# A change to a kernel

A Trainium2 kernel in raw Bass. Each change is traced through the code before it is run; then its result is given, and at the end why.

## The inputs

From the reference program:

~~~python
kernel_name = 'mk_adaln_d1_jaxref_r8_e9b776'
~~~

The reference program's inputs, by name, type and shape:

~~~text
L0_attn_x: float32 [4, 1024, 128]
L0_attn_W_up: float32 [128, 128]
L0_attn_W_v: float32 [128, 128]
L0_attn_W_proj: float32 [128, 128]
L0_attn_identity: float32 [128]
L0_attn_W_scan_raw: float32 [128, 128]
L0_ffn_gate_w: float32 [128, 8]
L0_ffn_w1: float32 [8, 128, 512]
L0_ffn_w2: float32 [8, 512, 128]
L0_c: float32 [4, 128]
L0_wmod: float32 [128, 768]
~~~

## The kernel

This version passes the check below. Parts that the changes do not touch are left out, as marked.

~~~python
from contextlib import ExitStack
import concourse.bass as bass
from concourse import mybir
F32 = mybir.dt.float32
I32 = mybir.dt.int32
ALU = mybir.AluOpType
ACT = mybir.ActivationFunctionType
AX = mybir.AxisListType.X
P = 128
LANES = 4
GROW, GROW_STEPS = (3.4445, -4.7750, 2.0315), 11
POLISH, POLISH_STEPS = (1.875, -1.25, 0.375), 3
POLAR_STEPS = GROW_STEPS + POLISH_STEPS
def adaln_block(nc, x, W_up, W_v, W_proj, identity, W_scan_raw, gate_w, w1, w2, c, wmod, out):
    B, T, C = x.shape
    E, _, F = w1.shape
    J = T // P
    HD = C // LANES
    KEYS = LANES - 1
    FC = F // P
    SCALE = float(HD) ** -0.5
    LEVELS = T.bit_length() - 1
    SPLIT = 2
    STEPS_BESIDE, STEPS_AFTER = 3, 2
    SCATTERS = 4
    assert C == P and J == 8
    SLOTS = 2 * J
    PAIRS = B // 2
    BLOCKS = 2 * SLOTS + E - 1
    MOST = 2 * P * J // P
    CHUNK = 8
    CHUNKS = -(-BLOCKS // CHUNK)
    ZERO_ROWS = 13
    assert BLOCKS % ZERO_ROWS == 0
    order = [(b, n) for pair in range(0, B, 2) for n in range(LEVELS) for b in (pair, pair + 1)]
    SA, CA, GA, SB, CB, GB = range(6)
    with ExitStack() as ctx:
        def sb(name, shape, dt=F32):
            return ctx.enter_context(nc.sbuf_tensor(name, shape, dt))
        def ps(name, shape):
            return ctx.enter_context(nc.psum_tensor(name, shape, F32))
        def sem(name):
            return ctx.enter_context(nc.semaphore(name))
        eye = sb("eye", [P, P])
# ... lines 45 to 55 left out
        ct_silu = sb("ct_silu", [P, B])
        mod = sb("mod", [P, B, 6, C])
        ident_row = sb("ident_row", [P // 2, C])
        ident = sb("ident", [P // 2, J, C])
        lane_sq = sb("lane_sq", [P, J, LANES])
        early_first = sb("early_first", [P, E])
        gram = sb("gram", [P, P])
# ... lines 63 to 70 left out
        q_sb = sb("q_sb", [P, B, J, C])
        v_sb = sb("v_sb", [P, B, J, C])
# ... lines 73 to 77 left out
        terms = sb("terms", [P, J, LANES, KEYS, HD])
# ... lines 79 to 94 left out
        newton = sb("newton", [P, 2, J, LANES])
        root = sb("root", [P, 2, J, LANES])
        sign, size = z[:, 0, 0:B], z[:, 0, B:2 * B]
        zeros = terms[:].rearrange("p j l m d -> p (j l m d)")[:, 0:ZERO_ROWS * C]
        h_t = sb("h_t", [P, J * P])
        stat = sb("stat", [P, B, 8, J])
        logit = sb("logit", [P, 2, SLOTS, E])
        top = sb("top", [P, 2, SLOTS])
        is_top = sb("is_top", [P, 2, SLOTS, E])
        first = sb("first", [P, 2, SLOTS])
        choice = sb("choice", [P, 2, E, SLOTS])
        chosen = sb("chosen", [P, E, SLOTS])
        second = sb("second", [P, 3, SLOTS])
        weight = sb("weight", [P, PAIRS, 2, SLOTS])
        w_out = sb("w_out", [P, B, C])
        upper = sb("upper", [P, P])
        none = sb("none", [P, P])
# ... lines 112 to 119 left out
        over = sb("over", [P, E, MOST])
# ... lines 121 to 127 left out
        row = sb("row", [P, PAIRS, 2, SLOTS], I32)
        passed = sb("passed", [1, BLOCKS, E - 1])
        expert_f = sb("expert_f", [1, BLOCKS])
        expert_of = sb("expert_of", [1, PAIRS, BLOCKS], I32)
        rows_sb = sb("rows_sb", [P, 2, CHUNK, C])
        rows_t = sb("rows_t", [P, 2, P])
        hid = sb("hid", [P, 2, F])
        hid_t = sb("hid_t", [P, 2, FC, P])
        sorted_h = [nc.dram_tensor(f"sorted_h{i}", (BLOCKS * P, C), F32).ap() for i in range(PAIRS)]
        sorted_y = [nc.dram_tensor(f"sorted_y{i}", (BLOCKS * P, C), F32).ap() for i in range(PAIRS)]
        ps_t = ps("ps_t", [P, J * P])
        ps_v = ps("ps_v", [P, J * P])
        ps_h = ps("ps_h", [P, 2, 512])
        ps_y = ps("ps_y", [P, 2, 512])
        weights_in, polar_in, mod_in, x_in, ident_in, experts_in = (
            sem(n) for n in ("weights_in", "polar_in", "mod_in", "x_in", "ident_in", "experts_in"))
        consts = sem("consts")
        dve_const = sem("dve_const")
        ident_ready = sem("ident_ready")
        wt_done, wt_copied = sem("wt_done"), sem("wt_copied")
        silu_exp, silu_ready = sem("silu_exp"), sem("silu_ready")
        mod_done, mod_copied, mod_ready = sem("mod_done"), sem("mod_copied"), sem("mod_ready")
# ... lines 150 to 155 left out
        rows_t_full, rows_t_ready, hid_full, hid_ready = (
            sem("rows_t_full"), sem("rows_t_ready"), sem("hid_full"), sem("hid_ready"))
        hid_t_full, hid_t_ready, y_full, y_ready = (
            sem("hid_t_full"), sem("hid_t_ready"), sem("y_full"), sem("y_ready"))
        zeros_ready, zeroed = sem("zeros_ready"), sem("zeroed")
        rows_in, rows_out = [sem("rows_in0"), sem("rows_in1")], [sem("rows_out0"), sem("rows_out1")]
        scattered = [sem(f"scattered{i}") for i in range(PAIRS)]
        gathered = [sem(f"gathered{b}") for b in range(B)]
        centred_ready, sq_ready, var_ready, var_ln, var_exp, h_ready = (
            sem("centred_ready"), sem("sq_ready"), sem("var_ready"), sem("var_ln"), sem("var_exp"), sem("h_ready"))
        left_in = [sem("left_in0"), sem("left_in1")]
# ... lines 167 to 172 left out
            sem("arg_ready"), sem("guess_ready"), sem("scaled_ready"), sem("half_ready"), sem("state_ready"))
        w_out_ready, qv_ready, scaled2_ready, h2_ready = (
            sem("w_out_ready"), sem("qv_ready"), sem("scaled2_ready"), sem("h2_ready"))
        lead_ready, second_exp, chosen_ready, place_ready = (
            sem("lead_ready"), sem("second_exp"), sem("chosen_ready"), sem("place_ready"))
        final_ready, stored = sem("final_ready"), sem("stored")
        dve_done, act_done, pool_done = sem("dve_done"), sem("act_done"), sem("pool_done")
        T_EARLY, V_EARLY = 3, 2
# ... lines 181 to 185 left out
        def put(position, *item):
            beside.setdefault(position, []).append(item)
        for pair in range(PAIRS):
# ... lines 189 to 221 left out
            else:
                put(at + 5, "scatter", pair, 0, 2 * SLOTS)
                load_at = at + 6
            put(load_at, "load", pair * CHUNKS)
            put(load_at, "load", pair * CHUNKS + 1)
            if pair == 0:
                position = load_at
        last_stage = len(order) - 1
        here = 0
        for i in range(BLOCKS + 3):
            put(position, "step", 0, i)
            here += 1
            if here == (STEPS_BESIDE if position <= last_stage else STEPS_AFTER) and position < load_at - 1:
                position, here = position + 1, 0
        last = load_at
        for i in range(BLOCKS + 3):
            put(last, "step", 1, i)
        for pair in range(PAIRS):
            for b in (2 * pair, 2 * pair + 1):
                put(last + 1 + b, "gather", b)
                put(last + 1 + b, "final", b)
        positions = max(beside) + 1
        h_users = [(("h", b), ("q", b)) for b in range(B)]
        for n in range(positions):
# ... lines 246 to 256 left out
        def run_beside(n, does):
            for kind, *of in beside.get(n, ()):
                if kind in does:
                    does[kind](*of)
        def centre_step(b):
            return 3 * b if b else 0
        def variance_step(b):
            return 3 * b + 1 if b else 1
# ... lines 265 to 268 left out
        LEFT_DMAS = 3
        def left_count(b, level):
            return 16 * LEFT_DMAS * sum(bb % 2 == b % 2 for bb, _ in order[:order.index((b, level)) + 1])
        block = ctx.enter_context(nc.Block())
        @block.sync
        def _(sp):
            sp.dma_start(scan_raw[:], W_scan_raw).then_inc(polar_in, 16)
            sp.dma_start(wmod_sb, wmod).then_inc(mod_in, 16)
            for b in range(B):
                sp.dma_start(x_sb[:, b], x[b].rearrange("(p j) c -> p j c", j=J)).then_inc(x_in, 16)
            sp.dma_start(w1_sb[:], w1.rearrange("e c f -> c e f")).then_inc(experts_in, 16)
            sp.dma_start(w2_sb[:], w2.rearrange("e (k p) c -> p e k c", p=P)).then_inc(experts_in, 16)
            sp.wait_ge(zeros_ready, 1)
            for pair in range(PAIRS):
                for a in range(BLOCKS // ZERO_ROWS):
                    sp.dma_start(sorted_h[pair].rearrange("(p a) c -> p (a c)", p=P)
                                 [:, a * ZERO_ROWS * C:(a + 1) * ZERO_ROWS * C], zeros).then_inc(zeroed, 16)
            sp.wait_ge(ident_ready, 1)
            for n, (b, level) in enumerate(order):
                d = 1 << level
                dst, src, mid = left[:, b % 2], q_sb[:, b], J // 2
                if level == 0:
                    sp.wait_ge(v_free, v_use["q", b] + 1)
                    if b >= 2:
                        sp.wait_ge(state_ready, order.index((b - 2, LEVELS - 1)) + 1)
                if d < J:
                    if level > 0:
                        sp.wait_ge(state_ready, order.index((b, level - 1)) + 1)
                    sp.dma_start(dst[:, d:J], src[:, 0:J - d]).then_inc(left_in[b % 2], 16)
                    sp.dma_start(dst[1:P, 0:d], src[0:P - 1, J - d:J]).then_inc(left_in[b % 2], 16)
                    sp.dma_start(dst[0:1, 0:d], ident[0:1, 0:d]).then_inc(left_in[b % 2], 16)
                else:
                    a = d // J
                    sp.wait_ge(half_ready, order.index((b, level - 1)) + 1)
                    sp.dma_start(dst[a:P, 0:mid], src[0:P - a, 0:mid]).then_inc(left_in[b % 2], 16)
                    sp.wait_ge(state_ready, order.index((b, level - 1)) + 1)
                    sp.dma_start(dst[a:P, mid:J], src[0:P - a, mid:J]).then_inc(left_in[b % 2], 16)
                    sp.dma_start(dst[0:a], ident[0:a]).then_inc(left_in[b % 2], 16)
            for b in range(B):
                sp.wait_ge(final_ready, b + 1)
                sp.dma_start(out[b].rearrange("(p j) c -> p j c", j=J), x_sb[:, b]).then_inc(stored, 16)
            sp.wait_ge(stored, 16 * B)
        @block.gpsimd
        def _(pool):
            nc.gpsimd.memset(eye[:], 0.0).then_inc(pool_done, 1)
            pool.wait_ge(pool_done, 1)
            nc.gpsimd.affine_select(out=eye[:], in_=eye[:], compare_op=ALU.not_equal, fill=1.0, base=0,
                                    pattern=[[-1, P]], channel_multiplier=1).then_inc(consts, 1)
            nc.gpsimd.memset(zeros, 0.0).then_inc(zeros_ready, 1)
            nc.gpsimd.memset(upper[:], 0.0).then_inc(pool_done, 1)
            pool.wait_ge(pool_done, 2)
            nc.gpsimd.affine_select(out=upper[:], in_=upper[:], compare_op=ALU.is_ge, fill=1.0, base=0,
                                    pattern=[[-1, P]], channel_multiplier=1).then_inc(consts, 1)
            nc.gpsimd.iota(many_i[:], [[P, MOST]], base=0, channel_multiplier=0).then_inc(consts, 1)
            nc.gpsimd.iota(block_no_i[:], [[1, BLOCKS]], base=0, channel_multiplier=0).then_inc(consts, 1)
            pool.wait_ge(ident_in, 16)
            nc.gpsimd.tensor_copy(ident[:], ident_row[:].rearrange("p (j c) -> p j c", j=1)
                                  .to_broadcast([P // 2, J, C])).then_inc(ident_ready, 1)
            tt = nc.gpsimd.tensor_tensor
            def differences(n):
                b, level = order[n]
                if level == 0:
                    pool.wait_ge(v_free, v_use["q", b] + 1)
                else:
                    pool.wait_ge(state_ready, order.index((b, level - 1)) + 1)
                if n >= 1:
                    pool.wait_ge(own_prod, n)
                    pool.wait_ge(pool_prod, 2 * n)
                q4 = q_sb[:, b].rearrange("p j (l d) -> p j l d", l=LANES)
                tt(keys[:], q4[:, :, 1:LANES, :], q4[:, :, 0:1, :].to_broadcast([P, J, KEYS, HD]),
                   ALU.subtract).then_inc(keys_ready, 1)
            def products(n):
                b, level = order[n]
                s = b % 2
                pool.wait_ge(left_in[s], left_count(b, level))
                for half in range(2):
                    at = slice(half * J // 2, (half + 1) * J // 2)
                    tt(both[:, s, at], q_sb[:, b, at], left[:, s, at], ALU.add).then_inc(both_ready, 1)
                pool.wait_ge(keys_ready, n + 1)
                if n >= 1:
                    pool.wait_ge(summed, 2 * n)
                l4 = left[:, s].rearrange("p j (l d) -> p j l d", l=LANES)
                tt(prod[:, J // 2:, SPLIT - 1], l4[:, J // 2:, SPLIT - 1:SPLIT, :].to_broadcast([P, J // 2, KEYS, HD]),
                   keys[:, J // 2:], ALU.mult).then_inc(pool_prod, 1)
                for l in range(SPLIT, LANES):
                    last = tt(prod[:, :, l], l4[:, :, l:l + 1, :].to_broadcast([P, J, KEYS, HD]), keys[:], ALU.mult)
                last.then_inc(pool_prod, 1)
            def add_terms(n):
                s = order[n][0] % 2
                pool.wait_ge(terms_ready, n + 1)
                tt(z[:, s].rearrange("p j (l d) -> p j l d", l=LANES), terms[:, :, :, 0], terms[:, :, :, 1],
                   ALU.add).then_inc(pool_sum, 1)
            def finish(n):
                b, level = order[n]
                s = b % 2
                pool.wait_ge(scaled_ready, n + 1)
                for half, ready in ((0, half_ready), (1, state_ready)):
                    at = slice(half * J // 2, (half + 1) * J // 2)
                    tt(q_sb[:, b, at], left[:, s, at], z[:, s, at], ALU.add).then_inc(ready, 1)
            def qv(b):
                pool.wait_ge(state_ready, order.index((b, LEVELS - 1)) + 1)
                tt(q_sb[:, b], q_sb[:, b], v_sb[:, b], ALU.mult).then_inc(qv_ready, 1)
            def shift(b):
                pool.wait_ge(scaled2_ready, b + 1)
                tt(q_sb[:, b], v_sb[:, b], mod[:, b, SB:SB + 1, :].to_broadcast([P, J, C]), ALU.add).then_inc(h2_ready, 1)
            def scatter(pair, start, end):
                if start == 0:
                    pool.wait_ge(place_ready, pair + 1)
                    pool.wait_ge(zeroed, 16 * PAIRS * (BLOCKS // ZERO_ROWS))
                for n in range(start, end):
                    k, i = divmod(n, SLOTS)
                    nc.gpsimd.indirect_dma_start(
                        out=sorted_h[pair], out_offset=bass.IndirectOffsetOnAxis(ap=row[:, pair, k, i:i + 1], axis=0),
                        in_=q_sb[:, 2 * pair + i // J, i % J, :], in_offset=None,
                        bounds_check=BLOCKS * P - 1).then_inc(scattered[pair], 16)
            def gather(b):
                pair = b // 2
                for a in range(2):
                    pool.wait_ge(rows_out[a], 16 * ((CHUNKS * (pair + 1) + 1 - a) // 2))
                for k, dst in ((0, v_sb), (1, q_sb)):
                    for j in range(J):
                        i = (b % 2) * J + j
                        nc.gpsimd.indirect_dma_start(
                            out=dst[:, b, j, :], out_offset=None, in_=sorted_y[pair],
                            in_offset=bass.IndirectOffsetOnAxis(ap=row[:, pair, k, i:i + 1], axis=0),
                            bounds_check=BLOCKS * P - 1).then_inc(gathered[b], 16)
            differences(0)
            products(0)
            differences(1)
            for n in range(positions):
                if n < len(order):
                    add_terms(n)
                    if n + 1 < len(order):
                        products(n + 1)
                    run_beside(n, {"scatter_early": scatter})
                    finish(n)
                    if n + 2 < len(order):
                        differences(n + 2)
                run_beside(n, {"scatter": scatter, "gather": gather, "shift": shift, "qv": qv})
        @block.scalar
        def _(act):
            act.dma_start(ct[:], c.rearrange("b c -> c b"), allow_slow_non_contiguous=True).then_inc(mod_in, 16)
# ... lines 411 to 488 left out
            def square_out(n):
                s = order[n][0] % 2
                act.wait_ge(z_ready, n + 1)
                nc.scalar.activation(z_sq[:, s], z[:, s], ACT.Square, scale=float(HD) ** -0.5).then_inc(zsq_ready, 1)
# ... lines 493 to 510 left out
            def count(pair):
                act.wait_ge(v_full, v_use["count", pair] + 1)
                nc.scalar.activation(counts[:].rearrange("p a n -> p (a n)"), ps_v[:, 0:2 * E * SLOTS],
                                     ACT.Copy).then_inc(v_free, 1)
            def chunk(dram, q):
                first = (q % CHUNKS) * CHUNK
                n = min(CHUNK, BLOCKS - first)
                return (dram[q // CHUNKS][first * P:(first + n) * P].rearrange("(k p) c -> p k c", p=P),
                        rows_sb[:, q % 2, 0:n])
            def load(q):
                if q >= 2:
                    act.wait_ge(rows_out[q % 2], 16 * (q // 2))
                if q % CHUNKS < 2:
                    act.wait_ge(scattered[q // CHUNKS], 16 * 2 * SLOTS)
                src, dst = chunk(sorted_h, q)
                act.dma_start(dst, src).then_inc(rows_in[q % 2], 16)
            def store(q):
                dst, src = chunk(sorted_y, q)
                act.dma_start(dst, src).then_inc(rows_out[q % 2], 16)
            def expert_step(pair, i):
                g = pair * BLOCKS + i
                if i < BLOCKS:
                    act.wait_ge(rows_t_full, g + 1)
                    if g >= 2:
                        act.wait_ge(hid_full, g - 1)
                    nc.scalar.activation(rows_t[:, g % 2], ps_y[:, 0, 0:P], ACT.Copy).then_inc(rows_t_ready, 1)
                if 0 <= i - 1 < BLOCKS:
                    act.wait_ge(hid_full, g)
                    if g >= 3:
                        act.wait_ge(hid_t_full, g - 2)
                    nc.scalar.activation(hid[:, (g - 1) % 2], ps_h[:, 0], ACT.Gelu).then_inc(hid_ready, 1)
                if 0 <= i - 2 < BLOCKS:
                    act.wait_ge(hid_t_full, g - 1)
                    if g >= 4:
                        act.wait_ge(y_full, g - 3)
                    nc.scalar.activation(hid_t[:, g % 2].rearrange("p f t -> p (f t)"), ps_h[:, 1],
                                         ACT.Copy).then_inc(hid_t_ready, 1)
                if 0 <= i - 3 < BLOCKS:
                    act.wait_ge(y_full, g - 2)
                    c, k = divmod(i - 3, CHUNK)
                    q = pair * CHUNKS + c
                    nc.scalar.activation(rows_sb[:, q % 2, k], ps_y[:, 1, 0:C], ACT.Copy).then_inc(y_ready, 1)
                    if k == CHUNK - 1 or i - 3 == BLOCKS - 1:
                        act.wait_ge(y_ready, g - 2)
                        store(q)
                c, k = divmod(i, CHUNK)
                if k == 5 and 2 <= c + 1 < CHUNKS:
                    load(pair * CHUNKS + c + 1)
            for n in range(positions):
                if n == len(order):
                    square_out(n - 1)
# ... lines 562 to 581 left out
        def _(pe):
            def transposes(src, key, ready=None):
                pe.wait_ge(t_free, t_use[key])
                for half in range(2):
                    if ready is not None:
                        pe.wait_ge(*ready[half])
                    for j in range(half * J // 2, (half + 1) * J // 2):
                        last = nc.tensor.transpose(ps_t[:, j * P:(j + 1) * P], src[:, j], eye[:])
                    last.then_inc(t_full, 1)
            def products(src_t, rhs, key, width, t_key):
                pe.wait_ge(v_free, v_use[key])
                for j in range(J):
                    if j % (J // 2) == 0:
                        pe.wait_ge(t_free, t_use[t_key] + j // (J // 2) + 1)
                    last = nc.tensor.matmul(ps_v[:, j * width:(j + 1) * width], src_t[:, j * P:(j + 1) * P], rhs,
                                            start=True, stop=True)
                last.then_inc(v_full, 1)
# ... lines 599 to 664 left out
                products(h_t, w_out[:, b], ("proj", b), C, ("qv", b))
            def gate_products(b):
                pe.wait_ge(h2_ready, b + 1)
                transposes(q_sb[:, b], ("h2", b))
                products(h_t, gate[:], ("gate", b), E, ("h2", b))
            def count(pair):
                pe.wait_ge(chosen_ready, pair + 1)
                pe.wait_ge(v_free, v_use["count", pair])
                each = chosen[:].rearrange("p e i -> p (e i)")
                nc.tensor.matmul(ps_v[:, 0:E * SLOTS], upper[:], each, start=True, stop=True)
                nc.tensor.matmul(ps_v[:, E * SLOTS:2 * E * SLOTS], ones[:], each, start=True,
                                 stop=True).then_inc(v_full, 1)
            def expert(pair, i):
                return nc.tensor.value_load(expert_of[0:1, pair, i:i + 1], min_val=0, max_val=E - 1)
            def expert_step(pair, i):
                g = pair * BLOCKS + i
                if i < BLOCKS:
                    c, k = divmod(i, CHUNK)
                    q = pair * CHUNKS + c
                    if k == 0:
                        pe.wait_ge(rows_in[q % 2], 16 * (q // 2 + 1))
                    if i == 0:
                        pe.wait_ge(place_ready, pair + 1)
                        pe.wait_ge(experts_in, 32)
                    if g >= 1:
                        pe.wait_ge(rows_t_ready, g)
                    nc.tensor.transpose(ps_y[:, 0, 0:P], rows_sb[:, q % 2, k], eye[:]).then_inc(rows_t_full, 1)
                if 0 <= i - 1 < BLOCKS:
                    e = expert(pair, i - 1)
                    pe.wait_ge(rows_t_ready, g)
                    if g >= 2:
                        pe.wait_ge(hid_ready, g - 1)
                    nc.tensor.matmul(ps_h[:, 0], rows_t[:, (g - 1) % 2], w1_sb[:, bass.ds(e, 1), :]
                                     .rearrange("p a f -> p (a f)"), start=True, stop=True).then_inc(hid_full, 1)
                if 0 <= i - 2 < BLOCKS:
                    pe.wait_ge(hid_ready, g - 1)
                    if g >= 3:
                        pe.wait_ge(hid_t_ready, g - 2)
                    for f in range(FC):
                        last = nc.tensor.transpose(ps_h[:, 1, f * P:(f + 1) * P], hid[:, g % 2, f * P:(f + 1) * P],
                                                   eye[:])
                    last.then_inc(hid_t_full, 1)
                if 0 <= i - 3 < BLOCKS:
                    e = expert(pair, i - 3)
                    pe.wait_ge(hid_t_ready, g - 2)
                    if g >= 4:
                        pe.wait_ge(y_ready, g - 3)
                    for f in range(FC):
                        last = nc.tensor.matmul(ps_y[:, 1, 0:C], hid_t[:, (g - 3) % 2, f],
                                                w2_sb[:, bass.ds(e, 1), f, :].rearrange("p a c -> p (a c)"),
                                                start=(f == 0), stop=(f == FC - 1))
                    last.then_inc(y_full, 1)
# ... lines 717 to 723 left out
        def _(dve):
            count = [0]
            def step(ins):
                ins.then_inc(dve_done, 1)
                count[0] += 1
                return count[0]
            def after(n):
                dve.wait_ge(dve_done, n)
# ... lines 732 to 756 left out
            def rows(b, m):
                return mod[:, b, m:m + 1, :].to_broadcast([P, J, C])
            def per_token(a):
                return a.rearrange("p (j c) -> p j c", c=1).to_broadcast([P, J, C])
# ... lines 761 to 793 left out
            def gate_rows():
                for m in (GA, GB):
                    n = step(ts(sign, mod[:, :, m], 0.0, 2.0, ALU.is_ge, ALU.mult))
                    n = step(stt(out=size, in0=mod[:, :, m], scalar=-1.0, in1=mod[:, :, m], op0=ALU.mult, op1=ALU.max))
                    after(n)
                    n = step(ts(size, size, 0.25, None, ALU.max))
                    after(n)
                    n = step(stt(out=mod[:, :, m], in0=sign, scalar=-1.0, in1=size, op0=ALU.add, op1=ALU.mult))
                    after(n)
# ... lines 803 to 832 left out
            gate_rows()
            dve.wait_ge(t_free, 3)
            tt(w_out[:], mod[:, :, GA], w_t[:, 2:3].to_broadcast([P, B, C]), ALU.mult).then_inc(w_out_ready, 1)
            dve.wait_ge(zeroed, 16 * PAIRS * (BLOCKS // ZERO_ROWS))
            def scores(n):
                b, level = order[n]
                s = b % 2
                dve.wait_ge(keys_ready, n + 1)
                dve.wait_ge(left_in[s], left_count(b, level))
                l4 = left[:, s].rearrange("p j (l d) -> p j l d", l=LANES)
                for l in range(SPLIT):
                    h = J // 2 if l == SPLIT - 1 else J
                    last = tt(prod[:, 0:h, l], l4[:, 0:h, l:l + 1, :].to_broadcast([P, h, KEYS, HD]), keys[:, 0:h],
                              ALU.mult)
                last.then_inc(own_prod, 1)
# ... lines 848 to 937 left out
            def weigh(pair):
                dve.wait_ge(second_exp, pair + 1)
                k = step(ts(second[:, 2], second[:, 1], 1.0, None, ALU.add))
                after(k)
                k = step(nc.vector.reciprocal(weight[:, pair, 0], second[:, 2]))
                after(k)
                after(step(tt(weight[:, pair, 1], second[:, 1], weight[:, pair, 0], ALU.mult)))
            def place_rows(pair):
                dve.wait_ge(v_free, v_use["count", pair] + 1)
                k = step(nc.vector.tensor_tensor_scan(run_total[:], counts[:, 1], none[:, 0:E * SLOTS], 0.0, ALU.add,
                                                      ALU.add))
                after(k)
                by_slot = run_total[:].rearrange("p (e i) -> p e i", e=E)
                k = step(nc.vector.tensor_copy(expert_end[:, 1:], by_slot[:, :, SLOTS - 1]))
                flat = place[:].rearrange("p e i -> p (e i)")
                m = step(tt(flat, run_total[:], counts[:, 1], ALU.subtract))
                after(k)
                k = step(tt(expert_count[:], expert_end[:, 1:], expert_end[:, 0:E], ALU.subtract))
                after(m)
                step(tt(flat, flat, counts[:, 0], ALU.add))
                after(k)
                k = step(tt(over[:], expert_count[:].rearrange("p (e n) -> p e n", n=1).to_broadcast([P, E, MOST]),
                            many[:].rearrange("p (e n) -> p e n", e=1).to_broadcast([P, E, MOST]), ALU.is_gt))
                after(k)
                k = step(nc.vector.tensor_reduce(blocks_of[:], over[:], AX, ALU.add))
                after(k)
                k = step(nc.vector.tensor_tensor_scan(blocks_end[:], blocks_of[:], none[:, 0:E], 0.0, ALU.add, ALU.add))
                after(k)
                k = step(tt(blocks_start[:], blocks_end[:], blocks_of[:], ALU.subtract))
                m = step(tt(passed[:], block_no[:].rearrange("p (n e) -> p n e", e=1).to_broadcast([1, BLOCKS, E - 1]),
                            blocks_end[0:1, 0:E - 1].rearrange("p (n e) -> p n e", n=1)
                            .to_broadcast([1, BLOCKS, E - 1]), ALU.is_ge))
                after(k)
                k = step(stt(out=pad[:], in0=blocks_start[:], scalar=float(P), in1=expert_end[:, 0:E], op0=ALU.mult,
                             op1=ALU.subtract))
                after(m)
                m = step(nc.vector.tensor_reduce(expert_f[:], passed[:], AX, ALU.add))
                after(k)
                k = step(tt(place[:], place[:], pad[:].rearrange("p (e i) -> p e i", i=1)
                            .to_broadcast([P, E, SLOTS]), ALU.add))
                after(m)
                step(nc.vector.tensor_copy(expert_of[:, pair], expert_f[:]))
                after(k)
                k = step(tt(masked[:], choice[:], place[:].rearrange("p (a e) i -> p a e i", a=1)
                            .to_broadcast([P, 2, E, SLOTS]), ALU.mult))
                after(k)
                k = step(nc.vector.tensor_reduce(row_f[:], masked[:].rearrange("p a e i -> p a i e"), AX, ALU.add))
                after(k)
                nc.vector.tensor_copy(row[:, pair], row_f[:]).then_inc(place_ready, 1)
            def final(b):
                dve.wait_ge(gathered[b], 16 * 2 * J)
                step(tt(v_sb[:, b], v_sb[:, b], per_token(weight[:, b // 2, 0, b % 2 * J:(b % 2 + 1) * J]), ALU.mult))
                k = step(tt(q_sb[:, b], q_sb[:, b], per_token(weight[:, b // 2, 1, b % 2 * J:(b % 2 + 1) * J]), ALU.mult))
                after(k)
                k = step(tt(v_sb[:, b], v_sb[:, b], q_sb[:, b], ALU.add))
                after(k)
                k = step(tt(v_sb[:, b], v_sb[:, b], rows(b, GB), ALU.mult))
                after(k)
                tt(x_sb[:, b], v_sb[:, b], x_sb[:, b], ALU.add).then_inc(final_ready, 1)
# ... lines 997 to 1015 left out
_INS = ['L0_attn_x', 'L0_attn_W_up', 'L0_attn_W_v', 'L0_attn_W_proj', 'L0_attn_identity', 'L0_attn_W_scan_raw',
        'L0_ffn_gate_w', 'L0_ffn_w1', 'L0_ffn_w2', 'L0_c', 'L0_wmod']
_OUTS = [((4, 1024, 128), 'float32')]
def kernel(**inputs):
# ... lines 1020 to 1025 left out
    for name in _INS:
        a = _np.ascontiguousarray(inputs[name])
        arrays[f"in_{name}_dram"] = a
        args.append(nc.dram_tensor(f"in_{name}_dram", a.shape, _mybir.dt.from_np(a.dtype), kind="ExternalInput").ap())
    for i, (shape, dtype) in enumerate(_OUTS):
        dt = _mybir.dt.from_np(_np.dtype(dtype))
        args.append(nc.dram_tensor(f"out_{i}_dram", shape, dt, kind="ExternalOutput").ap())
# ... lines 1033 to 1037 left out
~~~

## The check

Each version is built for the chip and then run in the instruction-level simulator with its race detector on. The run must end, and the outputs must be finite and agree with the reference within bounds. A version can fail by a data race, a semaphore race, a deadlock, NaN or inf, wrong values, a read of memory that it has not written, or a refusal by the build. The simulator fills memory that was never written with NaN and refuses most reads of bytes that still belong to an earlier tile. The race detector takes semaphore waits and drains, with what follows from them, as order. Queue order serves between TensorE's matmuls and transposes, except in the row-tile case below; on another engine it does not order a compute instruction's write after an earlier compute instruction's read, whatever the distance. It also counts as data races, when nothing orders them, two engines on one PSUM bank and 32-partition quadrant, reads included; two matmuls from different row tiles of one tiling mode into one bank and quadrant; and two Pool instructions in which different Q7 cores both read or both write the same 16 partitions, the cores being counted from each operand's start partition. A wait on an engine's compute instruction covers its earlier compute instructions. Most reads of SBUF or PSUM bytes last written under another tensor's name are refused, padding included.

## Change 1, to the kernel above

~~~diff
--- before.py
+++ after.py
@@ -28,8 +28,10 @@
     PAIRS = B // 2
     BLOCKS = 2 * SLOTS + E - 1
     MOST = 2 * P * J // P
-    CHUNK = 8
+    CHUNK, BUFFERS = 4, 4
     CHUNKS = -(-BLOCKS // CHUNK)
+    WIDE = C + 2
+    BACK_ROWS = 2 * SLOTS * P
     ZERO_ROWS = 13
     assert BLOCKS % ZERO_ROWS == 0
     order = [(b, n) for pair in range(0, B, 2) for n in range(LEVELS) for b in (pair, pair + 1)]
@@ -56,7 +58,7 @@
         ct_silu = sb("ct_silu", [P, B])
         mod = sb("mod", [P, B, 6, C])
         ident_row = sb("ident_row", [P // 2, C])
-        ident = sb("ident", [P // 2, J, C])
+        ident = ident_row[:].rearrange("p (j c) -> p j c", j=1).to_broadcast([P // 2, J, C])
         lane_sq = sb("lane_sq", [P, J, LANES])
         early_first = sb("early_first", [P, E])
         gram = sb("gram", [P, P])
@@ -95,7 +97,8 @@
         newton = sb("newton", [P, 2, J, LANES])
         root = sb("root", [P, 2, J, LANES])
         sign, size = z[:, 0, 0:B], z[:, 0, B:2 * B]
-        zeros = terms[:].rearrange("p j l m d -> p (j l m d)")[:, 0:ZERO_ROWS * C]
+        empty = terms[:].rearrange("p j l m d -> p (j l m d)")[:, 0:ZERO_ROWS * WIDE].rearrange(
+            "p (a c) -> p a c", c=WIDE)
         h_t = sb("h_t", [P, J * P])
         stat = sb("stat", [P, B, 8, J])
         logit = sb("logit", [P, 2, SLOTS, E])
@@ -105,7 +108,6 @@
         choice = sb("choice", [P, 2, E, SLOTS])
         chosen = sb("chosen", [P, E, SLOTS])
         second = sb("second", [P, 3, SLOTS])
-        weight = sb("weight", [P, PAIRS, 2, SLOTS])
         w_out = sb("w_out", [P, B, C])
         upper = sb("upper", [P, P])
         none = sb("none", [P, P])
@@ -129,12 +131,17 @@
         passed = sb("passed", [1, BLOCKS, E - 1])
         expert_f = sb("expert_f", [1, BLOCKS])
         expert_of = sb("expert_of", [1, PAIRS, BLOCKS], I32)
-        rows_sb = sb("rows_sb", [P, 2, CHUNK, C])
+        rows_sb = sb("rows_sb", [P, BUFFERS, CHUNK, WIDE])
+        back_row = sb("back_row", [P, BUFFERS, CHUNK], I32)
         rows_t = sb("rows_t", [P, 2, P])
         hid = sb("hid", [P, 2, F])
         hid_t = sb("hid_t", [P, 2, FC, P])
-        sorted_h = [nc.dram_tensor(f"sorted_h{i}", (BLOCKS * P, C), F32).ap() for i in range(PAIRS)]
-        sorted_y = [nc.dram_tensor(f"sorted_y{i}", (BLOCKS * P, C), F32).ap() for i in range(PAIRS)]
+        sorted_h = [nc.dram_tensor(f"sorted_h{i}", (BLOCKS * P, WIDE), F32).ap() for i in range(PAIRS)]
+        back_y = [nc.dram_tensor(f"back_y{i}", (BACK_ROWS + P, C), F32).ap() for i in range(PAIRS)]
+        h2 = sb("h2", [P, SLOTS, WIDE])
+        tags = sb("tags", [P, 2, SLOTS, 2])
+        tag_i = sb("tag_i", [P, 2, SLOTS], I32)
+        spare_i = sb("spare_i", [P, ZERO_ROWS], I32)
         ps_t = ps("ps_t", [P, J * P])
         ps_v = ps("ps_v", [P, J * P])
         ps_h = ps("ps_h", [P, 2, 512])
@@ -143,7 +150,6 @@
             sem(n) for n in ("weights_in", "polar_in", "mod_in", "x_in", "ident_in", "experts_in"))
         consts = sem("consts")
         dve_const = sem("dve_const")
-        ident_ready = sem("ident_ready")
         wt_done, wt_copied = sem("wt_done"), sem("wt_copied")
         silu_exp, silu_ready = sem("silu_exp"), sem("silu_ready")
         mod_done, mod_copied, mod_ready = sem("mod_done"), sem("mod_copied"), sem("mod_ready")
@@ -157,10 +163,11 @@
             sem("rows_t_full"), sem("rows_t_ready"), sem("hid_full"), sem("hid_ready"))
         hid_t_full, hid_t_ready, y_full, y_ready = (
             sem("hid_t_full"), sem("hid_t_ready"), sem("y_full"), sem("y_ready"))
-        zeros_ready, zeroed = sem("zeros_ready"), sem("zeroed")
-        rows_in, rows_out = [sem("rows_in0"), sem("rows_in1")], [sem("rows_out0"), sem("rows_out1")]
-        scattered = [sem(f"scattered{i}") for i in range(PAIRS)]
-        gathered = [sem(f"gathered{b}") for b in range(B)]
+        empty_ready, emptied, tagged = sem("empty_ready"), sem("emptied"), sem("tagged")
+        rows_in = [sem(f"rows_in{i}") for i in range(BUFFERS)]
+        rows_back = [sem(f"rows_back{i}") for i in range(BUFFERS)]
+        scattered = [sem(f"scattered{b}") for b in range(B)]
+        back_in = [sem(f"back_in{b}") for b in range(B)]
         centred_ready, sq_ready, var_ready, var_ln, var_exp, h_ready = (
             sem("centred_ready"), sem("sq_ready"), sem("var_ready"), sem("var_ln"), sem("var_exp"), sem("h_ready"))
         left_in = [sem("left_in0"), sem("left_in1")]
@@ -173,8 +180,9 @@
             sem("arg_ready"), sem("guess_ready"), sem("scaled_ready"), sem("half_ready"), sem("state_ready"))
         w_out_ready, qv_ready, scaled2_ready, h2_ready = (
             sem("w_out_ready"), sem("qv_ready"), sem("scaled2_ready"), sem("h2_ready"))
-        lead_ready, second_exp, chosen_ready, place_ready = (
-            sem("lead_ready"), sem("second_exp"), sem("chosen_ready"), sem("place_ready"))
+        lead_ready, second_exp, chosen_ready, place_ready, weight_ready, back_row_ready = (
+            sem("lead_ready"), sem("second_exp"), sem("chosen_ready"), sem("place_ready"), sem("weight_ready"),
+            sem("back_row_ready"))
         final_ready, stored = sem("final_ready"), sem("stored")
         dve_done, act_done, pool_done = sem("dve_done"), sem("act_done"), sem("pool_done")
         T_EARLY, V_EARLY = 3, 2
@@ -222,24 +230,26 @@
             else:
                 put(at + 5, "scatter", pair, 0, 2 * SLOTS)
                 load_at = at + 6
-            put(load_at, "load", pair * CHUNKS)
-            put(load_at, "load", pair * CHUNKS + 1)
+            for q in range(pair * CHUNKS, pair * CHUNKS + BUFFERS):
+                put(load_at, "load", q)
             if pair == 0:
                 position = load_at
         last_stage = len(order) - 1
+        def put_step(position, pair, i, here):
+            put(position, "step", pair, i)
+            if i >= 3:
+                put(position, "back_early" if here < 2 and position <= last_stage else "back", pair, i - 3)
         here = 0
         for i in range(BLOCKS + 3):
-            put(position, "step", 0, i)
+            put_step(position, 0, i, here)
             here += 1
-            if here == (STEPS_BESIDE if position <= last_stage else STEPS_AFTER) and position < load_at - 1:
+            while here >= (STEPS_BESIDE if position <= last_stage else STEPS_AFTER) and position < load_at - 1:
                 position, here = position + 1, 0
         last = load_at
         for i in range(BLOCKS + 3):
-            put(last, "step", 1, i)
-        for pair in range(PAIRS):
-            for b in (2 * pair, 2 * pair + 1):
-                put(last + 1 + b, "gather", b)
-                put(last + 1 + b, "final", b)
+            put_step(last, 1, i, i)
+        for b in range(B):
+            put(last + (0 if b < 2 else 1), "final", b)
         positions = max(beside) + 1
         h_users = [(("h", b), ("q", b)) for b in range(B)]
         for n in range(positions):
@@ -269,6 +279,13 @@
         LEFT_DMAS = 3
         def left_count(b, level):
             return 16 * LEFT_DMAS * sum(bb % 2 == b % 2 for bb, _ in order[:order.index((b, level)) + 1])
+        def chunk_blocks(q):
+            return min(CHUNK, BLOCKS - q % CHUNKS * CHUNK)
+        def back_count(q):
+            return 16 * sum(chunk_blocks(r) for r in range(q % BUFFERS, q + 1, BUFFERS))
+        def in_chunk(pair, i):
+            q = pair * CHUNKS + i // CHUNK
+            return q, q % BUFFERS, i % CHUNK
         block = ctx.enter_context(nc.Block())
         @block.sync
         def _(sp):
@@ -278,12 +295,12 @@
                 sp.dma_start(x_sb[:, b], x[b].rearrange("(p j) c -> p j c", j=J)).then_inc(x_in, 16)
             sp.dma_start(w1_sb[:], w1.rearrange("e c f -> c e f")).then_inc(experts_in, 16)
             sp.dma_start(w2_sb[:], w2.rearrange("e (k p) c -> p e k c", p=P)).then_inc(experts_in, 16)
-            sp.wait_ge(zeros_ready, 1)
+            sp.wait_ge(empty_ready, 1)
             for pair in range(PAIRS):
                 for a in range(BLOCKS // ZERO_ROWS):
-                    sp.dma_start(sorted_h[pair].rearrange("(p a) c -> p (a c)", p=P)
-                                 [:, a * ZERO_ROWS * C:(a + 1) * ZERO_ROWS * C], zeros).then_inc(zeroed, 16)
-            sp.wait_ge(ident_ready, 1)
+                    sp.dma_start(sorted_h[pair].rearrange("(a p) c -> p a c", p=P)
+                                 [:, a * ZERO_ROWS:(a + 1) * ZERO_ROWS], empty).then_inc(emptied, 16)
+            sp.wait_ge(ident_in, 16)
             for n, (b, level) in enumerate(order):
                 d = 1 << level
                 dst, src, mid = left[:, b % 2], q_sb[:, b], J // 2
@@ -305,6 +322,14 @@
                     sp.dma_start(dst[a:P, mid:J], src[0:P - a, mid:J]).then_inc(left_in[b % 2], 16)
                     sp.dma_start(dst[0:a], ident[0:a]).then_inc(left_in[b % 2], 16)
             for b in range(B):
+                if b % 2 == 0:
+                    for q in range((b // 2 + 1) * CHUNKS - BUFFERS, (b // 2 + 1) * CHUNKS):
+                        sp.wait_ge(rows_back[q % BUFFERS], back_count(q))
+                for k, dst in enumerate((v_sb, q_sb)):
+                    start = (b % 2 * 2 + k) * J * P
+                    sp.dma_start(dst[:, b], back_y[b // 2][start:start + J * P]
+                                 .rearrange("(p j) c -> p j c", j=J)).then_inc(back_in[b], 16)
+            for b in range(B):
                 sp.wait_ge(final_ready, b + 1)
                 sp.dma_start(out[b].rearrange("(p j) c -> p j c", j=J), x_sb[:, b]).then_inc(stored, 16)
             sp.wait_ge(stored, 16 * B)
@@ -314,16 +339,20 @@
             pool.wait_ge(pool_done, 1)
             nc.gpsimd.affine_select(out=eye[:], in_=eye[:], compare_op=ALU.not_equal, fill=1.0, base=0,
                                     pattern=[[-1, P]], channel_multiplier=1).then_inc(consts, 1)
-            nc.gpsimd.memset(zeros, 0.0).then_inc(zeros_ready, 1)
+            nc.gpsimd.memset(empty, 0.0).then_inc(tagged, 1)
+            nc.gpsimd.iota(spare_i[:], [[0, ZERO_ROWS]], base=BACK_ROWS, channel_multiplier=1).then_inc(tagged, 1)
+            for k in range(2):
+                nc.gpsimd.iota(tag_i[:, k], [[2 * J * P, 2], [1, J]], base=k * J * P,
+                               channel_multiplier=J).then_inc(tagged, 1)
+            pool.wait_ge(tagged, 4)
+            nc.gpsimd.tensor_copy(empty[:, :, C], spare_i[:]).then_inc(empty_ready, 1)
+            nc.gpsimd.tensor_copy(tags[:, :, :, 0], tag_i[:]).then_inc(tagged, 1)
             nc.gpsimd.memset(upper[:], 0.0).then_inc(pool_done, 1)
             pool.wait_ge(pool_done, 2)
             nc.gpsimd.affine_select(out=upper[:], in_=upper[:], compare_op=ALU.is_ge, fill=1.0, base=0,
                                     pattern=[[-1, P]], channel_multiplier=1).then_inc(consts, 1)
             nc.gpsimd.iota(many_i[:], [[P, MOST]], base=0, channel_multiplier=0).then_inc(consts, 1)
             nc.gpsimd.iota(block_no_i[:], [[1, BLOCKS]], base=0, channel_multiplier=0).then_inc(consts, 1)
-            pool.wait_ge(ident_in, 16)
-            nc.gpsimd.tensor_copy(ident[:], ident_row[:].rearrange("p (j c) -> p j c", j=1)
-                                  .to_broadcast([P // 2, J, C])).then_inc(ident_ready, 1)
             tt = nc.gpsimd.tensor_tensor
             def differences(n):
                 b, level = order[n]
@@ -369,29 +398,42 @@
                 pool.wait_ge(state_ready, order.index((b, LEVELS - 1)) + 1)
                 tt(q_sb[:, b], q_sb[:, b], v_sb[:, b], ALU.mult).then_inc(qv_ready, 1)
             def shift(b):
+                s = b % 2
                 pool.wait_ge(scaled2_ready, b + 1)
-                tt(q_sb[:, b], v_sb[:, b], mod[:, b, SB:SB + 1, :].to_broadcast([P, J, C]), ALU.add).then_inc(h2_ready, 1)
+                if b >= 2:
+                    pool.wait_ge(scattered[b - 2], 16 * 2 * J)
+                tt(h2[:, s * J:(s + 1) * J, 0:C], v_sb[:, b], mod[:, b, SB:SB + 1, :].to_broadcast([P, J, C]),
+                   ALU.add).then_inc(h2_ready, 1)
+            tag_count = [5]
             def scatter(pair, start, end):
                 if start == 0:
                     pool.wait_ge(place_ready, pair + 1)
-                    pool.wait_ge(zeroed, 16 * PAIRS * (BLOCKS // ZERO_ROWS))
+                    pool.wait_ge(weight_ready, pair + 1)
+                    pool.wait_ge(emptied, 16 * PAIRS * (BLOCKS // ZERO_ROWS))
                 for n in range(start, end):
                     k, i = divmod(n, SLOTS)
+                    b = 2 * pair + i // J
+                    if i % J == 0:
+                        if k == 1:
+                            pool.wait_ge(scattered[b], 16 * J)
+                        nc.gpsimd.tensor_copy(h2[:, i:i + J, C:], tags[:, k, i:i + J]).then_inc(tagged, 1)
+                        tag_count[0] += 1
+                        pool.wait_ge(tagged, tag_count[0])
                     nc.gpsimd.indirect_dma_start(
                         out=sorted_h[pair], out_offset=bass.IndirectOffsetOnAxis(ap=row[:, pair, k, i:i + 1], axis=0),
-                        in_=q_sb[:, 2 * pair + i // J, i % J, :], in_offset=None,
-                        bounds_check=BLOCKS * P - 1).then_inc(scattered[pair], 16)
-            def gather(b):
-                pair = b // 2
-                for a in range(2):
-                    pool.wait_ge(rows_out[a], 16 * ((CHUNKS * (pair + 1) + 1 - a) // 2))
-                for k, dst in ((0, v_sb), (1, q_sb)):
-                    for j in range(J):
-                        i = (b % 2) * J + j
-                        nc.gpsimd.indirect_dma_start(
-                            out=dst[:, b, j, :], out_offset=None, in_=sorted_y[pair],
-                            in_offset=bass.IndirectOffsetOnAxis(ap=row[:, pair, k, i:i + 1], axis=0),
-                            bounds_check=BLOCKS * P - 1).then_inc(gathered[b], 16)
+                        in_=h2[:, i, :], in_offset=None, bounds_check=BLOCKS * P - 1).then_inc(scattered[b], 16)
+            def back(pair, i):
+                q, buf, k = in_chunk(pair, i)
+                n = chunk_blocks(q)
+                if k == 0:
+                    pool.wait_ge(rows_in[buf], 16 * (q // BUFFERS + 1))
+                    nc.gpsimd.tensor_copy(back_row[:, buf, 0:n], rows_sb[:, buf, 0:n, C]).then_inc(back_row_ready, 1)
+                    pool.wait_ge(back_row_ready, q + 1)
+                pool.wait_ge(y_ready, pair * BLOCKS + i + 1)
+                nc.gpsimd.indirect_dma_start(
+                    out=back_y[pair], out_offset=bass.IndirectOffsetOnAxis(ap=back_row[:, buf, k:k + 1], axis=0),
+                    in_=rows_sb[:, buf, k, 0:C], in_offset=None,
+                    bounds_check=BACK_ROWS + P - 1).then_inc(rows_back[buf], 16)
             differences(0)
             products(0)
             differences(1)
@@ -400,11 +442,11 @@
                     add_terms(n)
                     if n + 1 < len(order):
                         products(n + 1)
-                    run_beside(n, {"scatter_early": scatter})
+                    run_beside(n, {"scatter_early": scatter, "back_early": back})
                     finish(n)
                     if n + 2 < len(order):
                         differences(n + 2)
-                run_beside(n, {"scatter": scatter, "gather": gather, "shift": shift, "qv": qv})
+                run_beside(n, {"scatter": scatter, "back": back, "shift": shift, "qv": qv})
         @block.scalar
         def _(act):
             act.dma_start(ct[:], c.rearrange("b c -> c b"), allow_slow_non_contiguous=True).then_inc(mod_in, 16)
@@ -512,21 +554,16 @@
                 act.wait_ge(v_full, v_use["count", pair] + 1)
                 nc.scalar.activation(counts[:].rearrange("p a n -> p (a n)"), ps_v[:, 0:2 * E * SLOTS],
                                      ACT.Copy).then_inc(v_free, 1)
-            def chunk(dram, q):
-                first = (q % CHUNKS) * CHUNK
-                n = min(CHUNK, BLOCKS - first)
-                return (dram[q // CHUNKS][first * P:(first + n) * P].rearrange("(k p) c -> p k c", p=P),
-                        rows_sb[:, q % 2, 0:n])
             def load(q):
-                if q >= 2:
-                    act.wait_ge(rows_out[q % 2], 16 * (q // 2))
-                if q % CHUNKS < 2:
-                    act.wait_ge(scattered[q // CHUNKS], 16 * 2 * SLOTS)
-                src, dst = chunk(sorted_h, q)
-                act.dma_start(dst, src).then_inc(rows_in[q % 2], 16)
-            def store(q):
-                dst, src = chunk(sorted_y, q)
-                act.dma_start(dst, src).then_inc(rows_out[q % 2], 16)
+                pair, c = divmod(q, CHUNKS)
+                if q >= BUFFERS:
+                    act.wait_ge(rows_back[q % BUFFERS], back_count(q - BUFFERS))
+                if c == 0:
+                    for b in (2 * pair, 2 * pair + 1):
+                        act.wait_ge(scattered[b], 16 * 2 * J)
+                n = chunk_blocks(q)
+                act.dma_start(rows_sb[:, q % BUFFERS, 0:n], sorted_h[pair][c * CHUNK * P:(c * CHUNK + n) * P]
+                              .rearrange("(k p) c -> p k c", p=P)).then_inc(rows_in[q % BUFFERS], 16)
             def expert_step(pair, i):
                 g = pair * BLOCKS + i
                 if i < BLOCKS:
@@ -547,15 +584,11 @@
                                          ACT.Copy).then_inc(hid_t_ready, 1)
                 if 0 <= i - 3 < BLOCKS:
                     act.wait_ge(y_full, g - 2)
-                    c, k = divmod(i - 3, CHUNK)
-                    q = pair * CHUNKS + c
-                    nc.scalar.activation(rows_sb[:, q % 2, k], ps_y[:, 1, 0:C], ACT.Copy).then_inc(y_ready, 1)
-                    if k == CHUNK - 1 or i - 3 == BLOCKS - 1:
-                        act.wait_ge(y_ready, g - 2)
-                        store(q)
-                c, k = divmod(i, CHUNK)
-                if k == 5 and 2 <= c + 1 < CHUNKS:
-                    load(pair * CHUNKS + c + 1)
+                    _, buf, k = in_chunk(pair, i - 3)
+                    nc.scalar.activation(rows_sb[:, buf, k, 0:C], ps_y[:, 1, 0:C], ACT.Copy,
+                                         scale=rows_sb[:, buf, k, C + 1:C + 2]).then_inc(y_ready, 1)
+                if i % CHUNK == 1 and BUFFERS <= i // CHUNK + 1 < CHUNKS:
+                    load(pair * CHUNKS + i // CHUNK + 1)
             for n in range(positions):
                 if n == len(order):
                     square_out(n - 1)
@@ -665,7 +698,7 @@
                 products(h_t, w_out[:, b], ("proj", b), C, ("qv", b))
             def gate_products(b):
                 pe.wait_ge(h2_ready, b + 1)
-                transposes(q_sb[:, b], ("h2", b))
+                transposes(h2[:, b % 2 * J:(b % 2 + 1) * J, 0:C], ("h2", b))
                 products(h_t, gate[:], ("gate", b), E, ("h2", b))
             def count(pair):
                 pe.wait_ge(chosen_ready, pair + 1)
@@ -679,16 +712,15 @@
             def expert_step(pair, i):
                 g = pair * BLOCKS + i
                 if i < BLOCKS:
-                    c, k = divmod(i, CHUNK)
-                    q = pair * CHUNKS + c
+                    q, buf, k = in_chunk(pair, i)
                     if k == 0:
-                        pe.wait_ge(rows_in[q % 2], 16 * (q // 2 + 1))
+                        pe.wait_ge(rows_in[buf], 16 * (q // BUFFERS + 1))
                     if i == 0:
                         pe.wait_ge(place_ready, pair + 1)
                         pe.wait_ge(experts_in, 32)
                     if g >= 1:
                         pe.wait_ge(rows_t_ready, g)
-                    nc.tensor.transpose(ps_y[:, 0, 0:P], rows_sb[:, q % 2, k], eye[:]).then_inc(rows_t_full, 1)
+                    nc.tensor.transpose(ps_y[:, 0, 0:P], rows_sb[:, buf, k, 0:C], eye[:]).then_inc(rows_t_full, 1)
                 if 0 <= i - 1 < BLOCKS:
                     e = expert(pair, i - 1)
                     pe.wait_ge(rows_t_ready, g)
@@ -833,7 +865,7 @@
             gate_rows()
             dve.wait_ge(t_free, 3)
             tt(w_out[:], mod[:, :, GA], w_t[:, 2:3].to_broadcast([P, B, C]), ALU.mult).then_inc(w_out_ready, 1)
-            dve.wait_ge(zeroed, 16 * PAIRS * (BLOCKS // ZERO_ROWS))
+            dve.wait_ge(emptied, 16 * PAIRS * (BLOCKS // ZERO_ROWS))
             def scores(n):
                 b, level = order[n]
                 s = b % 2
@@ -939,9 +971,9 @@
                 dve.wait_ge(second_exp, pair + 1)
                 k = step(ts(second[:, 2], second[:, 1], 1.0, None, ALU.add))
                 after(k)
-                k = step(nc.vector.reciprocal(weight[:, pair, 0], second[:, 2]))
-                after(k)
-                after(step(tt(weight[:, pair, 1], second[:, 1], weight[:, pair, 0], ALU.mult)))
+                k = step(nc.vector.reciprocal(tags[:, 0, :, 1], second[:, 2]))
+                after(k)
+                tt(tags[:, 1, :, 1], second[:, 1], tags[:, 0, :, 1], ALU.mult).then_inc(weight_ready, 1)
             def place_rows(pair):
                 dve.wait_ge(v_free, v_use["count", pair] + 1)
                 k = step(nc.vector.tensor_tensor_scan(run_total[:], counts[:, 1], none[:, 0:E * SLOTS], 0.0, ALU.add,
@@ -985,10 +1017,7 @@
                 after(k)
                 nc.vector.tensor_copy(row[:, pair], row_f[:]).then_inc(place_ready, 1)
             def final(b):
-                dve.wait_ge(gathered[b], 16 * 2 * J)
-                step(tt(v_sb[:, b], v_sb[:, b], per_token(weight[:, b // 2, 0, b % 2 * J:(b % 2 + 1) * J]), ALU.mult))
-                k = step(tt(q_sb[:, b], q_sb[:, b], per_token(weight[:, b // 2, 1, b % 2 * J:(b % 2 + 1) * J]), ALU.mult))
-                after(k)
+                dve.wait_ge(back_in[b], 16 * 2)
                 k = step(tt(v_sb[:, b], v_sb[:, b], q_sb[:, b], ALU.add))
                 after(k)
                 k = step(tt(v_sb[:, b], v_sb[:, b], rows(b, GB), ALU.mult))
~~~

### Trace

1. The diff, in its order.
- Constants: CHUNK 8 to 4, BUFFERS 4, WIDE = C+2, BACK_ROWS.
- `ident` becomes a zero-step view of `ident_row`. `zeros` becomes `empty` with 130-wide rows. `weight` is dropped.
- `rows_sb` is [P,4,4,130]. New: `back_row`, `h2`, `tags`, `tag_i`, `spare_i`, and DRAM `back_y` with 4096+128 rows. `sorted_h` is 130 wide and `sorted_y` goes.
- Semaphores: `rows_in`/`rows_back` per buffer, `scattered`/`back_in` per batch, `tagged`, `weight_ready`, `back_row_ready`.
- Schedule: four initial loads, `put_step` with `back_early`/`back`, gathers removed, `final` moved.
- SP: clears by block row, waits `ident_in`, and reads back `back_y`.
- Pool: tag set-up, `shift` into `h2`, `scatter` with tags, new `back`.
- ACT: `load`, a scaled output copy, no store. PE: new sources. DVE: `weigh`, `final`.

2. Sizes. `BLOCKS % 13 == 0` with BLOCKS = 31+E fits E=8, giving 39. CHUNKS = 10 and the last chunk has 3 blocks. `empty` takes 13*130 = 1690 of the 3072 elements of `terms`. SBUF growth per partition is +8320 (`h2`) +128 (`rows_sb`) +256+128+52+64 −4096−256 = 4596 bytes. The whole total cannot be formed from the printed lines.

3. Set-up on Pool. `tagged` receives memset 1, iota 1, iotas 2, and the wait is for 4. The copy into `empty[:, :, C]` follows that wait, and SP waits `empty_ready`. The copy into `tags[..., 0]` raises `tagged` to 5. Is that copy ordered before its first reader in `scatter`? The memset of `upper` follows it, and `pool.wait_ge(pool_done, 2)` covers it. `tag_count` begins at 5, so the first h2 tag copy makes 6 and the wait is for 6.

4. Tag values. `tag_i[:, k]` has 16 entries, pattern 2 x 8: value s*2048 + k*1024 + 8p + j. SP reads from (b%2*2+k)*1024 with "(p j)", which is 8p+j. For b=1, k=1, p=3, j=2: 3072+26 on both sides. The maximum is 4095, exact in fp32. The pattern has 3 dims against a [P,16] output, with equal counts; the Trainium skill does not say whether the builder minds.

5. Empty rows. `"(a p) c -> p a c"` puts 4096+p at row a*128+p with weight 0. A block load puts such a row on partition p, so the offsets in one back DMA are distinct. The Trainium skill's DMA page asks for unique indices within one indirect DMA; this meets it.

6. Across DMAs, do two blocks write one spare row? There are 39*128 = 4992 sorted rows and 4096 scattered rows, two for each token, so 896 spare rows per pair over 128 addresses. Several back DMAs write row 4096+p. `back` waits for y_ready but not for the preceding back DMA, so among blocks fewer than four chunks apart these writes are unordered. No line reads rows 4096 and up: SP reads at most 4095. The values cannot matter. Whether the detector resolves the rows named by an offset operand is the open point. The old kernel issued 32 unordered scatters into one `sorted_h`, with distinct rows, so a detector that took the whole tensor per DMA and ignored queue order would have refused it. That does not settle exact-row tracking.

7. `scattered`. For k=1, `wait_ge(scattered[b], 128)`: only the eight k=0 DMAs of b have been issued, so this wait means all eight landed before the h2 tag columns change. `load` at c==0 waits for 256 for both b. `shift(2)` waits for scattered[0] at 256 before overwriting h2's first half; PE's reads of that half precede place_ready through the gate and count chain. Pair 0's scatter must come earlier in Pool order; its placement is left out in part.

8. `tags[..., 1]`. DVE writes in `weigh`, then raises `weight_ready`, and `scatter` waits. Can weigh(1) overwrite while pair 0's tag copies read? weigh(1) needs second_exp, which needs gate logits of b=2 and 3, which need h2_ready after shift(2)'s and shift(3)'s waits on scattered[0] and scattered[1]. That chain closes it. The place of `weigh` against `scatter` lies in lines left out.

9. Loads and buffers. Loads 0..3 come at once. Load c comes at step 4c−3: c=4 at i=13, c=9 at i=33. Load 4 waits rows_back[0] ≥ 64, from blocks 0..3, whose backs go with steps 3..6. The distance is seven steps, at least two positions at three steps each, so Pool has passed them. Load 10 waits rows_back[2] at back_count(6): chunks 2 and 6, 8 blocks, 128. Load 13 waits back_count(9): chunks 1, 5, 9, 4+4+3 = 11 blocks, 176. `rows_in` for q=13 on buffer 1 is 16*4 = 64, from loads 1, 5, 9, 13. Correct.

10. Can later increments meet an earlier rows_back wait? Backs of q=10 need load 10, which waited for the full count of q=6. SP waits q=6..9 for pair 0 and 16..19 for pair 1, each covering buffers 2,3,0,1 and 0..3. These totals are unambiguous.

11. `back`. At k==0 it waits for rows_in, copies column C to `back_row`, and waits q+1: one copy per chunk, twenty in all. Overwriting `back_row` follows rows_in, which followed rows_back of q−4, so the offset reads are over. ACT writes 0:C after y_full, which follows PE's transpose and PE's rows_in wait; its scale column C+1 comes by the same load. An fp32 [P,1] SBUF scale is a pointer operand in the Trainium skill's ScalarE page. y_ready waits pair*39+i+1, one increment per block.

12. Deadlock through `back_early`: at stage n Pool waits for y_ready of that position's first two steps before `finish(n)`. If ACT or PE waits on `finish(n)` first, a cycle forms. ACT's and PE's main loops are left out; no printed line shows such a wait. In the last position the backs follow one another without stage work. Pair 1's scatter is put before pair 0's remaining backs there, and it needs no load that those backs feed.

13. Read-back and final. SP writes v_sb and q_sb after the rows_back waits; shift's read of v_sb and PE's use of q_sb lie upstream of the gate chain. `back_in` carries two DMAs and DVE waits 32. The sum v+q already has its weights, then GB, then x. Values agree with the old form. SP waits for rows_back before any final_ready wait, so final(0) is not held by out stores.

14. `ident` as a DMA source has step 0 in j; a source may repeat by the Trainium skill's DMA rules. `ident[0:a]` reaches 64 partitions at most. SP waits `ident_in` directly. `emptied` counts 16*2*3 = 96, waited for on Pool before the first scatter and on DVE before `terms` is reused.

15. Weighing. Every count, tag and buffer reuse closes. The riskiest access is the repeated unordered write of spare rows 4096+p, never read, which would be a data race only if indirect rows are tracked exactly without queue order. The next is the early back wait; `pool.wait_ge(y_ready, ...)` meets increments that the printed schedule places at the same position. The forecast is a pass, with the data race as the main alternative.

Verdict before the run: it passes the check (chance of passing: 64 in 100).

### Result

The version failed with a data race.

~~~text
RaceCondition: Single-core race (core 0)
WRITE(back_y0) without proper synchronization with prior op WRITE(back_y0) that updates rows_back1 to 16, but this WRITE only waited on rows_back1 >= 0. Both are SDMA packets (numbered per (queue, engine) ring, over the whole run, in the order their producers registered them): prior is packet #36 on SWDGE queue 0 (qPoolDynamic) engine 9; current is packet #40 on SWDGE queue 0 (qPoolDynamic) engine 9: same ring (engine 9), but no packet from #36 up to (not including) #40 carries DMB or WB, and a bit on the later packet itself orders nothing before it. Remedy: DMB or WB on the earlier packet (or [cut]
Prior Instruction I-1081 :  PL DMACopy out=[dt.float32@back_y0_set:[[128, 4224], [1, 128]]] in=[dt.float32@rows_sb_set+520:[[2080, 128], [1, 128]], dt.int32@back_row_set+4:[[16, 128], [1, 1]], R[Pool_val_4223_1079]] queue=qPoolDynamic mode=Copy oob_is_err=True cce_op=AluOpType.bypass single_packet=False ant_dge_precooked=False  update:S[rows_back1]+=16
Current Instruction I-1124 :  PL DMACopy out=[dt.float32@back_y0_set:[[128, 4224], [1, 128]]] in=[dt.float32@rows_sb_set+1040:[[2080, 128], [1, 128]], dt.int32@back_row_set+8:[[16, 128], [1, 1]], R[Pool_val_4223_1122]] queue=qPoolDynamic mode=Copy oob_is_err=True cce_op=AluOpType.bypass single_packet=False ant_dge_precooked=False  update:S[rows_back2]+=16
~~~

## Trying a fix

Step 6 found it: block 4 (offset 520, `rows_back1`) and block 8 (offset 1040, `rows_back2`) both hold empty rows tagged 4096+p, so their back DMAs overwrite one `back_y0` row unordered. Distinct spare rows for all 39 blocks remove the overlap without serializing `back`.

~~~diff
--- before.py
+++ after.py
@@ -138,9 +138,9 @@
         hid_t = sb("hid_t", [P, 2, FC, P])
         sorted_h = [nc.dram_tensor(f"sorted_h{i}", (BLOCKS * P, WIDE), F32).ap() for i in range(PAIRS)]
-        back_y = [nc.dram_tensor(f"back_y{i}", (BACK_ROWS + P, C), F32).ap() for i in range(PAIRS)]
+        back_y = [nc.dram_tensor(f"back_y{i}", (BACK_ROWS + BLOCKS * P, C), F32).ap() for i in range(PAIRS)]
         h2 = sb("h2", [P, SLOTS, WIDE])
         tags = sb("tags", [P, 2, SLOTS, 2])
         tag_i = sb("tag_i", [P, 2, SLOTS], I32)
-        spare_i = sb("spare_i", [P, ZERO_ROWS], I32)
+        spare_i = sb("spare_i", [P, BLOCKS], I32)
         ps_t = ps("ps_t", [P, J * P])
         ps_v = ps("ps_v", [P, J * P])
@@ -296,7 +296,7 @@
             sp.dma_start(w1_sb[:], w1.rearrange("e c f -> c e f")).then_inc(experts_in, 16)
             sp.dma_start(w2_sb[:], w2.rearrange("e (k p) c -> p e k c", p=P)).then_inc(experts_in, 16)
-            sp.wait_ge(empty_ready, 1)
-            for pair in range(PAIRS):
-                for a in range(BLOCKS // ZERO_ROWS):
+            for a in range(BLOCKS // ZERO_ROWS):
+                sp.wait_ge(empty_ready, a + 1)
+                for pair in range(PAIRS):
                     sp.dma_start(sorted_h[pair].rearrange("(a p) c -> p a c", p=P)
                                  [:, a * ZERO_ROWS:(a + 1) * ZERO_ROWS], empty).then_inc(emptied, 16)
@@ -341,10 +341,13 @@
                                     pattern=[[-1, P]], channel_multiplier=1).then_inc(consts, 1)
             nc.gpsimd.memset(empty, 0.0).then_inc(tagged, 1)
-            nc.gpsimd.iota(spare_i[:], [[0, ZERO_ROWS]], base=BACK_ROWS, channel_multiplier=1).then_inc(tagged, 1)
+            nc.gpsimd.iota(spare_i[:], [[P, BLOCKS]], base=BACK_ROWS, channel_multiplier=1).then_inc(tagged, 1)
             for k in range(2):
                 nc.gpsimd.iota(tag_i[:, k], [[2 * J * P, 2], [1, J]], base=k * J * P,
                                channel_multiplier=J).then_inc(tagged, 1)
             pool.wait_ge(tagged, 4)
-            nc.gpsimd.tensor_copy(empty[:, :, C], spare_i[:]).then_inc(empty_ready, 1)
+            for a in range(BLOCKS // ZERO_ROWS):
+                if a >= 1:
+                    pool.wait_ge(emptied, 16 * PAIRS * a)
+                nc.gpsimd.tensor_copy(empty[:, :, C], spare_i[:, a * ZERO_ROWS:(a + 1) * ZERO_ROWS]).then_inc(empty_ready, 1)
             nc.gpsimd.tensor_copy(tags[:, :, :, 0], tag_i[:]).then_inc(tagged, 1)
             nc.gpsimd.memset(upper[:], 0.0).then_inc(pool_done, 1)
@@ -434,5 +437,5 @@
                     out=back_y[pair], out_offset=bass.IndirectOffsetOnAxis(ap=back_row[:, buf, k:k + 1], axis=0),
                     in_=rows_sb[:, buf, k, 0:C], in_offset=None,
-                    bounds_check=BACK_ROWS + P - 1).then_inc(rows_back[buf], 16)
+                    bounds_check=BACK_ROWS + BLOCKS * P - 1).then_inc(rows_back[buf], 16)
             differences(0)
             products(0)
~~~

Sorted row a*128+p now carries 4096+a*128+p, at most 9087, so no two back DMAs of a pair share a row. Pool rewrites the tag column only after both clears of the previous window, at `emptied` 32 and 64; SP waits `empty_ready` 1, 2, 3. `spare_i` grows 104 bytes per partition. No cycle is visible; a second race that the first one hid is the main risk. Chance of passing: 80 in 100.

The patched version passed the check.

The pass confirms that repeated spare rows were the fault and that no other race, deadlock or wrong value stood behind it in the simulator; the patched version was not run on a chip. The patch cures the fault, and backs of nearby blocks, such as 4 and 8, stay unordered. It gives up overlap in set-up: Pool now waits for `emptied` at 32 and 64 before `tags`, `upper` and the later constants. The larger `spare_i` and `back_y` cost space.

## Why change 1 failed

The rule that decides the case is in the message and in the Trainium skill's DMA page: one ring does not order a later write after an earlier write, so the kernel needs a wait for completion between them. `back` waits for `rows_in`, `back_row_ready` and `y_ready`. For the back DMA of block 8 none of these covers that of block 4: the first `load` that waits for `rows_back` comes at step 13, after the `y_ready` increment of block 8.

Before the change `store` wrote each chunk to its own rows of `sorted_y`, padding included, so no two output DMAs of a pair shared a row.

On a chip nothing is harmed. SP reads rows up to 4095, and no printed line reads a spare row; only the checker objects.

The trace in hindsight. Step 6 found the mechanism, then excused it: "Whether the detector resolves the rows named by an offset operand is the open point." The alternatives were not worked through. Exact tracking sees a repeated spare row; whole-tensor tracking sees every pair of writes overlap. Either reports it, and the old unordered scatters into `sorted_h`, with distinct rows, speak against the coarse one. Only a detector blind to indirect writes, or one that credited queue order to DMAs, would pass. The conditions that step 15 set for a race, exact rows and no queue order, were therefore the ones to expect, not an unlikely case.

"The values cannot matter" is true of the output but no defence, since the check fails unordered access to the same memory whatever the data, and does not take the order of a DMA ring as order between two writes. Step 6's own 896 over 128 made the collision certain.

The early back wait of step 12, named in step 15 as the next risk, was no fault: the patched version keeps it and passes.

To carry over. When padding rows of an indirect scatter are sent to a dump area, count how many land on each address across all DMAs, and find the completion wait between any two that share one; that nobody reads the area does not excuse the race in this check.
